# A change to a kernel

A Trainium2 kernel in raw Bass. Each change is traced through the code before it is run; then its result is given, and at the end why.

## The inputs

From the reference program:

~~~python
kernel_name = 'mk_gnn_ffn_d4_gnn_r8_38f386'
~~~

The reference program's inputs, by name, type and shape:

~~~text
x: float32 [6250, 256]
src: int32 [100000]
dst: int32 [100000]
edge_weight: float32 [100000]
L0_ffn_gate_w: float32 [256, 8]
L0_ffn_gate_b: float32 [8]
L0_ffn_w1: float32 [8, 256, 1024]
L0_ffn_b1: float32 [8, 1024]
L0_ffn_w2: float32 [8, 1024, 256]
L0_ffn_b2: float32 [8, 256]
L1_gnn_W: float32 [256, 256]
L1_gnn_a_left: float32 [8, 32]
L1_gnn_a_right: float32 [8, 32]
L1_ffn_weight: float32 [256, 256]
L1_ffn_bias: float32 [256]
L2_gnn_W: float32 [256, 256]
L2_gnn_b: float32 [256]
L2_gnn_bn_w: float32 [256]
L2_gnn_bn_b: float32 [256]
L2_ffn_gate_w: float32 [256, 8]
L2_ffn_gate_b: float32 [8]
L2_ffn_W1: float32 [8, 256, 512]
L2_ffn_b1: float32 [8, 512]
L2_ffn_W2: float32 [8, 512, 256]
L2_ffn_b2: float32 [8, 256]
L3_gnn_W_gcn: float32 [256, 64]
L3_gnn_b_gcn: float32 [64]
L3_gnn_g0: float32 [64]
L3_gnn_beta0: float32 [64]
L3_gnn_W1: float32 [64, 256]
L3_gnn_a_src1: float32 [4, 64]
L3_gnn_a_dst1: float32 [4, 64]
L3_gnn_b1: float32 [256]
L3_gnn_g1: float32 [256]
L3_gnn_beta1: float32 [256]
L3_gnn_W2: float32 [256, 256]
L3_gnn_a_src2: float32 [4, 64]
L3_gnn_a_dst2: float32 [4, 64]
L3_gnn_b2: float32 [256]
L3_gnn_g2: float32 [256]
L3_gnn_beta2: float32 [256]
L3_ffn_Wg: float32 [256, 8]
L3_ffn_bg: float32 [8]
L3_ffn_W1: float32 [8, 256, 512]
L3_ffn_b1: float32 [8, 512]
L3_ffn_W2: float32 [8, 512, 256]
L3_ffn_b2: float32 [8, 256]
~~~

## The kernel

This version passes the check below. Parts that the changes do not touch are left out, as marked.

~~~python
import numpy as np
import concourse.bass as bass
from concourse import mybir
from contextlib import ExitStack
F32 = mybir.dt.float32
BF16 = mybir.dt.bfloat16
I32 = mybir.dt.int32
ALU = mybir.AluOpType
ACT = mybir.ActivationFunctionType
AX = mybir.AxisListType
DVE, PE, ACTE, SPE = mybir.EngineType.DVE, mybir.EngineType.PE, mybir.EngineType.Activation, mybir.EngineType.SP
P = 128
N_NODES, D, N_EDGES = 6250, 256, 100000
# ... lines 14 to 17 left out
J = 14
CH = P * J
NC = -(-N_EDGES // CH)
# ... lines 21 to 25 left out
HELP_EVERY, HELP_SLOT = 4, 1
HELP_FIRST = HELP_EVERY + HELP_SLOT
HELPED = range(HELP_FIRST, NC - 1, HELP_EVERY)
HELP_LOAD = 16
# ... lines 30 to 41 left out
    def sb(self, name, shape, dt=F32):
        return self.stack.enter_context(self.nc.sbuf_tensor(f"{self.name}_{name}", shape, dt))
    def ps(self, name, shape, dt=F32):
        return self.stack.enter_context(self.nc.psum_tensor(f"{self.name}_{name}", shape, dt))
    def sem(self, name):
        self.sems.append(self.nc.alloc_semaphore(f"{self.name}_{name}"))
        return self.sems[-1]
class Chain:
    def __init__(self, eng, sem, base=0):
        self.eng, self.sem, self.base, self.n = eng, sem, base, 0
    def do(self, ins, wait=True):
        ins.then_inc(self.sem, 1)
        self.n += 1
        if wait:
            self.eng.wait_ge(self.sem, self.base + self.n)
# ... lines 57 to 63 left out
    return bass.AP(tensor=ap.tensor, offset=offset, ap=[list(d) for d in dims])
def registers(nc, engine, values, most, waited):
    if waited:
        _, loaded = nc.values_load_multi_w_load_instructions(values, engines=(engine,), min_val=0, max_val=most)
    else:
        _, loaded = nc.values_load_multi_w_load_instructions(values, engines=(engine,), min_val=0, max_val=most,
                                                             skip_runtime_bounds_check_because="the program has made them itself, in this range")
    return loaded
# ... lines 72 to 92 left out
class EdgeTables:
    BLOCKS = NC // 2
    def __init__(self, nc, g, ph, spare):
# ... lines 96 to 120 left out
        (self.blank, self.d_in, self.s_in, self.help_in, self.no_src, self.rs_done, self.ops, self.rs_t, self.rs_ready, self.hot, self.hot_used,
         self.hist_done, self.hist_ready, self.off_done, self.below_done, self.kept, self.numbers, self.listed, self.looked_up, self.low_ready, self.next_done,
         self.stored, self.tri_ready, self.firsts, self.first_done, self.cast) = (
            ph.sem(n) for n in ("edges_blank", "d_in", "s_in", "help_in", "no_src", "rs_done", "ops", "rs_t", "rs_ready", "hot", "hot_used",
                                "hist_done", "hist_ready", "off_done", "below_done", "kept", "numbers", "listed", "looked_up", "low_ready", "next_done",
                                "edges_stored", "tri_ready", "firsts", "first_done", "cast"))
    def load(self, sp):
        g, around = self.g, self.around
        dst, src, full = g.dst_dram, g.src_dram, NC - 1
        e0 = full * CH
        sp.wait_ge(self.blank, 2)
        sp.dma_start(around[:, 1:full, :], dram_view(dst, CH - 1, [[J, P], [CH, full - 1], [1, J + 2]])).then_inc(self.d_in, 16)
        sp.dma_start(around[1:P, 0, :], dram_view(dst, J - 1, [[J, P - 1], [1, J + 2]])).then_inc(self.d_in, 16)
        sp.dma_start(around[0:1, 0, 1:J + 2], dram_view(dst, 0, [[J, 1], [1, J + 1]])).then_inc(self.d_in, 16)
        sp.dma_start(around[0:LP, full, :], dram_view(dst, e0 - 1, [[J, LP], [1, J + 2]])).then_inc(self.d_in, 16)
        sp.dma_start(around[LP:LP + 1, full, 0:LR + 1], dram_view(dst, e0 + LP * J - 1, [[J, 1], [1, LR + 1]])).then_inc(self.d_in, 16)
        sp.wait_ge(self.no_src, 1)
        sp.dma_start(g.src_idx[:, 0:full * J].rearrange("p (c j) -> p c j", j=J),
                     dram_view(src, 0, [[J, P], [CH, full], [1, J]])).then_inc(self.s_in, 16)
        sp.dma_start(g.src_idx[0:LP, full * J:NC * J], dram_view(src, e0, [[J, LP], [1, J]])).then_inc(self.s_in, 16)
        sp.dma_start(g.src_idx[LP:LP + 1, full * J:full * J + LR], dram_view(src, e0 + LP * J, [[J, 1], [1, LR]])).then_inc(self.s_in, 16)
        sp.dma_start(dram_view(g.help_dram, 0, [[P, len(HELPED)], [1, P], [1, 1]]), dram_view(src, HELP_FIRST * CH + J - 1, [[HELP_EVERY * CH, len(HELPED)], [J, P], [1, 1]]), allow_slow_non_contiguous=True).then_inc(self.help_in, 16)
        sp.wait_ge(self.cast, 1)
        sp.dma_start(g.dst_blocks.rearrange("(p c) j -> p (c j)", p=P), self.dstf[:, :]).then_inc(self.kept, 16)
    def store(self, sp):
# ... lines 146 to 148 left out
        sp.wait_ge(self.help_in, 16)
# ... lines 150 to 305 left out
    def turn(self, pe):
        pe.wait_ge(self.hist_ready, 2)
        self.nc.tensor.transpose(self.p_below, self.below[:, :], self.g.ident[0:NT, 0:NT]).then_inc(self.below_done, 1)
# ... lines 309 to 321 left out
    sb = lambda n, s, d=F32: nc.keep.enter_context(nc.sbuf_tensor(n, s, d))
# ... lines 323 to 341 left out
    g.help_dram = dr("help_dram", [1, len(HELPED) * P], I32)
    g.filled = nc.alloc_semaphore("filled")
    return g
R = 4
# ... lines 346 to 373 left out
class GroupNorms:
    def __init__(self, nc, g, ph, tag="g"):
# ... lines 376 to 380 left out
        self.first, self.second = Chain(dv, self.varied), Chain(dv, self.fitted)
# ... lines 382 to 403 left out
    def wait_fit(self, eng, n):
        eng.wait_ge(self.fitted, 2 * (n + 1))
# ... lines 406 to 416 left out
class Products:
# ... lines 418 to 425 left out
    def scalar(self, ac):
# ... lines 427 to 429 left out
        def normalise(i, s):
# ... lines 431 to 433 left out
            else:
                f = self.g.agg[:, bass.ds(i, 1), 0:self.kb * kp].rearrange("p a d -> p (a d)")
# ... lines 436 to 441 left out
    def tensor(self, pe, rhs):
# ... lines 443 to 445 left out
        def turn(i, s):
            pe.wait_ge(self.normal, i + 3)
            pe.wait_ge(self.copied, i + 1)
            if kp < P:
                pe.nop(nofuse=True)
            for b in range(kb):
                last = nc.tensor.transpose(self.p_x[s][0:kp, b, :], self.xn[:, s, b * kp:(b + 1) * kp], self.g.ident[:, :])
            last.then_inc(self.turned, 1)
# ... lines 454 to 459 left out
        ahead(pe, NT, turn, multiply)
def ahead_of_all(n, first, second):
    first(0, 0)
    for i in range(n):
        if i + 1 < n:
            first(i + 1, (i + 1) % 2)
        second(i, i % 2)
LAG = 4
class FedProducts(Products):
# ... lines 469 to 471 left out
    def scalar(self, ac, before=None, behind=None):
# ... lines 473 to 493 left out
    def tensor(self, pe, rhs):
        nc = self.nc
        def turn(i, s):
            pe.wait_ge(self.normal, i + 1)
            if i >= 2:
                pe.wait_ge(self.copied, i - 1)
            for b in range(2):
                last = nc.tensor.transpose(self.p_x[s][:, b, :], self.xn[:, s, b * P:(b + 1) * P], self.g.ident[:, :])
            last.then_inc(self.turned, 1)
# ... lines 503 to 509 left out
        ahead_of_all(NT, turn, multiply)
class Combining:
    NB = 3
    def __init__(self, nc, g, ph, weights):
# ... lines 514 to 517 left out
        self.used = ph.sem("used")
        self.got = [ph.sem(f"got{s}") for s in range(self.NB)]
    def load(self, sp, n):
        if n >= self.NB:
            sp.wait_ge(self.used, self.K * GROUP * (n - self.NB + 1))
        for k in range(self.K):
            at = k * NP + n * GROUP * P
            sp.dma_start(self.row[:, n % self.NB, k, :, :], self.g.back[at:at + GROUP * P, :].rearrange("(t p) d -> p t d", p=P)).then_inc(self.got[n % self.NB], 16)
    def add(self, dv, n, u, k):
        V, i = self.nc.vector, n * GROUP + u
        if u == 0 and k == 0:
            dv.wait_ge(self.got[n % self.NB], 16 * self.K * (n // self.NB + 1))
        if k:
            dv.wait_ge(self.used, self.K * i + k)
        x, row = self.g.x[:, i, :], self.row[:, n % self.NB, k, u, :]
        if self.weights[k] is None:
            V.tensor_tensor(x, x, row, ALU.add).then_inc(self.used, 1)
        else:
            V.scalar_tensor_tensor(out=x, in0=row, scalar=self.weights[k][:, i:i + 1], in1=x, op0=ALU.mult, op1=ALU.add).then_inc(self.used, 1)
    def take_stats(self, dv, n, u):
        dv.wait_ge(self.used, self.K * (n * GROUP + u + 1))
# ... lines 539 to 563 left out
def gat_table(nc, g, name, w, a_left, a_right, heads, din, out_in, table, inject, from_x, weights=None):
    H, C, KB = heads, D // heads, -(-din // P)
    kp = min(din, P)
    cols = D + 3 * H
    with Phase(nc, name) as ph:
# ... lines 569 to 590 left out
        def in_groups(eng, body):
# ... lines 592 to 597 left out
            with eng.Fori(1, NG // 2) as i:
# ... lines 599 to 602 left out
        with nc.Block() as block:
            @block.sync
            def _(sp):
# ... lines 606 to 609 left out
                if fed:
                    for n in range(3):
                        feed.load(sp, n)
                def store(n, s):
                    if fed and n + 3 < NG:
                        feed.load(sp, n + 3)
                    sp.wait_ge(prod.taken, GROUP * n + GROUP + ahead_by)
                    sp.dma_start(table[bass.ds(n * GROUP * P, GROUP * P), :].rearrange("(t p) d -> p t d", p=P), row[:, s, :, 0:D + H]).then_inc(stored[s], 16)
# ... lines 618 to 625 left out
            def _(gp):
                nc.gpsimd.iota(who[:, :, :], [[P, 2], [-C, H]], base=0, channel_multiplier=1).then_inc(seq, 1)
                def scatter(n, s):
                    if not (isinstance(n, int) and n < 2):
                        gp.wait_ge(scattered[s], 16 * GROUP * ((n - s) // 2))
                    nc.gpsimd.tensor_copy(idx[:, s, :], g.first_edge[:, bass.ds(n * GROUP, GROUP)]).then_inc(idx_ready, 1)
# ... lines 632 to 641 left out
            def _(dv):
# ... lines 643 to 668 left out
                def room(n, s):
                    if not (isinstance(n, int) and n < 2):
# ... lines 671 to 706 left out
ATT = ("sides", "left", "forward", "carry_old", "carry", "blocked", "old", "merged", "backward", "carry_back", "blocked_back", "maximum",
# ... lines 708 to 710 left out
assert 16 % R == 0
def gather_pass(nc, g, name, table, width, heads=0, inject=None, begun=False):
    H = heads
# ... lines 714 to 716 left out
    n_att = len(ATT)
    step = {n: k + 1 for k, n in enumerate(ATT)}
    with Phase(nc, name) as ph:
        rows = ph.sb("rows", [P, R, J, W])
        hot = ph.sb("hot", [P, J, P])
        more_hot, more_near = ph.sb("more_hot", [P, 2, P]), ph.sb("more_near", [P, J])
        win = ph.sb("win", [P, W])
        moved = ph.sb("moved", [P, 2, 2 * P])
        base = ph.sb("base", [P, NT + 1])
        base_i = ph.sb("base_i", [P, NT + 1], I32)
        bank = lambda n: ph.ps(n, [P, 512])
        p_win = bank("p_win")
        p_out = [bank(f"p_out{k}") for k in range(2)]
        seq, setup_v, squared, halves, used, copied, placed, shifted, added = (
            ph.sem(n) for n in ("seq", "setup_v", "squared", "halves", "used", "copied", "placed", "shifted", "added"))
        more_near_ready, more_parts, more_used, more_copied, more_shifted, more_added = (
            ph.sem(n) for n in ("more_near_ready", "more_parts", "more_used", "more_copied", "more_shifted", "more_added"))
# ... lines 734 to 741 stand in the diff
            B = R if H == 4 else R // 2
            inj = ph.sb("inj", [P, 2, B, J, Q])
            reset = ph.sb("reset", [Q, 2, B, 2, P])
            a, b, m = ph.sb("a", [P, Q, J]), ph.sb("b", [P, H, J]), ph.sb("m", [P, H, J])
            fifth, z_top = ph.sb("fifth", [P, 3 * HJ + H]), ph.sb("z_top", [P, HJ + H])
            e = fifth[:, 0:2 * HJ + H]
            old = ph.sb("old", [1, H])
            carry = ph.sb("carry", [Q, R, P + 1])
            back = ph.sb("back", [H, P + 1])
            resets_f, resets_b = ph.sb("resets_f", [P, Q, J]), ph.sb("resets_b", [P, H, J])
            fold, minus = ph.sb("fold", [1, H]), ph.sb("minus", [1, H])
            p_turn, p_f, p_w, p_v, p_z = (bank(n) for n in ("p_turn", "p_f", "p_w", "p_v", "p_z"))
            p_1, p_3, p_2, p_4 = p_turn[0:Q, 0:P], p_turn[0:H, P:2 * P], p_turn[:, 2 * P:2 * P + Q], p_turn[:, 2 * P + Q:2 * P + Q + H]
            flat_v, flat_a = p_v[:, 0:Q * J], p_v[:, Q * J:2 * Q * J]
            v, most = (t.rearrange("p (q j) -> p q j", q=Q) for t in (flat_v, flat_a))
            z = p_z[:, 0:3 * HJ + H]
            weight = p_w[:, 0:HJ].rearrange("p (j h) -> p j h", h=H)
            att, weighed, turned, exped, factor, scaled, spread = (
                ph.sem(n) for n in ("att", "weighed", "turned", "exped", "factor", "scaled", "spread"))
            side = [ph.sem(f"side{s}") for s in range(2)]
        def turns(eng, body):
            for c in range(R):
                body(c, c)
            length = 2 * R if H else R
            with eng.Fori(0, (NC - 2 * R) // length) as i:
                for k in range(R, R + length):
                    body(length * i + k, k)
            for c in range(NC - R, NC):
                body(c, c)
        slot = lambda k: k // B % 2
        assert NC % (2 * R) == 0 and J % 2 == 0
        first_of = lambda c: isinstance(c, int) and c == 0
        last_of = lambda c: isinstance(c, int) and c == NC - 1
        def info(engine, c, k, n):
            return registers(nc, engine, g.chunk_info[0:1, bass.ds(c, 1), k:k + n].rearrange("p a k -> p (a k)"), NT - 1 if engine == DVE else P, waited=False)
# ... lines 777 to 789 stand in the diff
                def load(b, s):
                    chunks = bass.ds(b * B, B)
                    sp.dma_start(inj[:, s, :, :, :].rearrange("p c j q -> p (c j q)"),
# ... lines 793 to 825 stand in the diff
                for c in range(NC):
                    s = c % R
                    if c >= R:
                        gp.wait_ge(used, 2 * (c - R) + 4)
                    for j in range(J - 1 if c in helped else J):
                        at = c * J + j
                        gp.indirect_dma_start(rows[:, s, j, 0:width + H], None, table, bass.IndirectOffsetOnAxis(g.src_idx[:, at:at + 1], 0)).then_inc(got[s], 16)
            @block.vector
            def _(dv):
                V = nc.vector
                once = Chain(dv, setup_v)
                dv.wait_ge(seq, 1)
                once.do(V.tensor_copy(base[:, :], base_i[:, :]))
                once.do(V.memset(g.agg_wide[:, NT if begun else 0:, 0:W], 0.0))
                V.sem_inc(added, 2)
                V.sem_inc(more_added, 1)
                if H:
                    V.sem_inc(scaled, 2)
                    once.do(V.memset(p_z[:, :], 0.0))
                    once.do(V.memset(carry[:, R - 1, P:P + 1], -BIG))
# ... lines 846 to 848 left out
                def attention(c, k):
                    s = k % R
# ... lines 851 to 855 left out
                    edges = bass.ds(c * J, J)
# ... lines 857 to 859 left out
                    def start():
                        dv.wait_ge(side[slot(k)], 32 * (c // (2 * B) + 1) if isinstance(c, int) else 16 // B * (c - k) + 32 * (k // (2 * B) + 1))
                        do("sides", V.tensor_copy(v, inj[:, slot(k), k % B, :, :].rearrange("p j q -> p q j")))
# ... lines 863 to 866 left out
                        do("carry_old", V.tensor_copy(carry[:, s, 0:1], carry[:, (s - 1) % R, P:P + 1]))
# ... lines 868 to 897 left out
                def weighted(c, s, half):
                    dv.wait_ge(exped, 3 * c + 3)
                    js = slice(half * HALF, (half + 1) * HALF)
                    x = rows[:, s, js, 0:width].rearrange("p j (h c) -> p j h c", h=H)
                    V.tensor_tensor(x, x, weight[:, js, :].unsqueeze(3).to_broadcast([P, HALF, H, C]), ALU.mult).then_inc(weighed, 1)
                def add(c, tile):
                    dv.wait_ge(shifted, c + 1)
                    for k in range(2):
                        into = g.agg_wide[:, bass.ds(tile + k, 1), 0:W].rearrange("p a w -> p (a w)")
                        V.tensor_tensor(into, into, p_out[k][:, 0:W], ALU.add).then_inc(added, 1)
                    dv.wait_ge(added, 2 * c + 4)
                def keep(c, tile):
                    dv.wait_ge(factor, c + 1)
                    kept = g.agg[:, bass.ds(tile, 1), 0:D].rearrange("p a (h c) -> p (a h) c", h=H)
                    V.tensor_tensor(kept, kept, p_f[:, 0:H].unsqueeze(2).to_broadcast([P, H, C]), ALU.mult).then_inc(scaled, 1)
                    kept = g.agg[:, bass.ds(tile, 1), D:D + Q].rearrange("p a (b h) -> p (a b) h", h=H)
                    V.tensor_tensor(kept, kept, p_f[:, 0:H].unsqueeze(1).to_broadcast([P, 2, H]), ALU.mult).then_inc(scaled, 1)
                    dv.wait_ge(scaled, 2 * c + 4)
                def further(c, tile, more):
                    dv.nop(nofuse=True)
                    with dv.If(0 < more):
                        before = earlier(DVE, c)
                        with dv.Fori(0, more) as r:
                            k = nc.s_assert_within(tile + 1 + r, 1, NT - 1, skip_runtime_bounds_check_because="the loop ends at the chunk's last tile")
                            q = before + r
                            V.tensor_scalar(more_near[:, :], g.near[:, bass.ds(c * J, J)], base[:, bass.ds(r + 1, 1)], None, ALU.subtract).then_inc(more_near_ready, 1)
# ... lines 924 to 931 left out
                            for u in range(2):
                                into = g.agg_wide[:, bass.ds(k + u, 1), 0:W].rearrange("p a w -> p (a w)")
# ... lines 934 to 936 left out
                def turn(c, k):
                    s = k % R
                    dv.nop(nofuse=True)
                    tile_before, tile, more = info(DVE, c, 0, 3)
                    ahead_of = H and not last_of(c)
                    if ahead_of:
                        start, carried, backward, carried_back, exponents = attention(c + 1, k + 1)
                        start()
                    if H:
                        weighted(c, s, 0)
                    if ahead_of:
                        carried()
                    if not first_of(c):
                        add(c - 1, tile_before)
                    if H:
                        keep(c, tile)
                    if ahead_of:
                        backward()
                    if H:
                        weighted(c, s, 1)
                    further(c, tile, more)
                    dv.nop(nofuse=True)
                    if ahead_of:
                        carried_back()
                        exponents()
# ... lines 962 to 964 left out
                turns(dv, turn)
# ... lines 966 to 969 left out
            def _(ac):
                def hots(c, half):
                    ac.wait_ge(used, 2 * c + half + 1)
                    for j in range(half * HALF, (half + 1) * HALF):
                        last = nc.scalar.activation(hot[:, j, :], g.iota[:, :], ACT.Square, scale=-1.0, bias=g.near[:, bass.ds(c * J + j, 1)])
                    last.then_inc(squared, 1)
                    ac.wait_ge(squared, 2 * c + half + 1)
                    ones = hot[:, half * HALF:(half + 1) * HALF, :].rearrange("p j n -> p (j n)")
                    nc.scalar.activation(ones, ones, ACT.Relu, scale=-1.0, bias=g.ones[:, 0:1]).then_inc(halves, 1)
                def place(c, s):
                    if not (isinstance(c, int) and c < 2):
# ... lines 981 to 983 left out
                    nc.scalar.activation(moved[:, s % 2, :], g.slide[:, bass.ds(at, 2 * P)], ACT.Identity).then_inc(placed, 1)
                def resets(c):
                    if not first_of(c):
                        ac.wait_ge(att, (c - 1) * n_att + step["backward"])
                    for out, q, t in ((resets_f, Q, g.fwd_reset), (resets_b, H, g.bwd_reset)):
                        nc.scalar.activation(out[:, :, :], t[:, bass.ds(c * J, J)].unsqueeze(1).to_broadcast([P, q, J]), ACT.Identity).then_inc(spread, 1)
# ... lines 990 to 997 left out
                def copy_win(c):
                    ac.wait_ge(used, 2 * c + 4)
# ... lines 1000 to 1002 left out
                def turn(c, k):
                    s = k % R
                    hots(c, 1)
                    if not last_of(c):
                        if H and not (isinstance(c, int) and c == NC - 2):
                            resets(c + 2)
                        place(c + 1, s + 1)
                        hots(c + 1, 0)
                        if H:
                            exps(c + 1, (s + 1) % R)
                    copy_win(c)
# ... lines 1014 to 1020 left out
                turns(ac, turn)
            @block.tensor
            def _(pe):
                nc.tensor.sem_inc(used, 2)
# ... lines 1025 to 1039 left out
                def further(c, s, more):
                    pe.nop(nofuse=True)
                    with pe.If(0 < more):
# ... lines 1043 to 1048 left out
                        with pe.Fori(0, more) as r:
# ... lines 1050 to 1060 left out
                def sums(c, s, j0, j1):
                    for j in range(j0, j1):
# ... lines 1063 to 1067 left out
                        if j % HALF == HALF - 1:
                            last.then_inc(used, 1)
                def turn(c, k):
                    s = k % R
                    nxt = (s + 1) % R
                    pe.nop(nofuse=True)
                    more, = info(PE, c, 2, 1)
                    pe.wait_ge(placed, c + 1)
                    t = (lambda k: turn_of(c + 1, nxt, k)) if H and not last_of(c) else (lambda k: None)
                    if H:
                        pe.wait_ge(exped, 3 * c + 1)
                        pe.wait_ge(scaled, 2 * c + 2)
                        nc.tensor.matmul(p_f[:, 0:H], g.ones[0:1, :], g.ones[0:1, 0:H], start=True, stop=False)
                        nc.tensor.matmul(p_f[:, 0:H], moved[0:1, s % 2, 0:P], minus[0:1, :], start=False, stop=False)
                        nc.tensor.matmul(p_f[:, 0:H], moved[0:1, s % 2, 0:P], fold[0:1, :], start=False, stop=True).then_inc(factor, 1)
                    else:
                        landed(pe, c, s)
                    t(0)
                    if not first_of(c):
                        shift_before(c, s)
                    t(1)
                    further(c, s, more)
                    pe.nop(nofuse=True)
                    if not first_of(c):
                        pe.wait_ge(copied, c)
                    sums(c, s, 0, SPLIT)
                    t(2)
                    sums(c, s, SPLIT, HALF)
                    t(3)
                    sums(c, s, HALF, J)
# ... lines 1098 to 1100 left out
                turns(pe, turn)
                shift_before(NC, NC)
def c_uses(c, s, n):
    return n * (c // R + 1) if isinstance(c, int) else n // R * (c - s) + n
def linear_layer(nc, g, name, table, heads, eps, w, bias, rows):
    H, C, NG = heads, D // heads, NT // GROUP
    with Phase(nc, name) as ph:
# ... lines 1108 to 1111 left out
        first, second = GroupNorms(nc, g, ph, "a"), GroupNorms(nc, g, ph, "b")
        prod = FedProducts(nc, g, ph, D, first)
# ... lines 1114 to 1120 left out
        with nc.Block() as block:
            @block.sync
            def _(sp):
                def load(n):
                    sp.dma_start(own[:, n % 2, :, :], table[n * GROUP * P:(n + 1) * GROUP * P, 0:D].rearrange("(t p) d -> p t d", p=P)).then_inc(loaded[n % 2], 16)
# ... lines 1126 to 1158 left out
            def _(dv):
# ... lines 1160 to 1203 left out
                for n in range(-1, NG + 1):
                    for u in range(GROUP):
                        if n + 1 < NG:
# ... lines 1207 to 1212 left out
                            if u >= 3:
                                for k in ((0, 1), (2, 3), (4, 5), (6,))[u - 3]:
                                    first.tile((n + 1) * GROUP + k)
# ... lines 1216 to 1295 left out
class TableWeights:
    def __init__(self, nc, g, ph, w, a_left, a_right, heads, KB, kp):
        self.nc, self.g, self.w, self.sides, self.H, self.KB, self.kp = nc, g, w, (a_left, a_right), heads, KB, kp
        H = heads
# ... lines 1300 to 1309 left out
    def load(self, sp):
        sp.dma_start(self.w_in[0:self.kp, 0:self.KB, :], self.w.rearrange("(b p) n -> p b n", p=self.kp)).then_inc(self.w_loaded, 16)
        for side, a in enumerate(self.sides):
            for ob in range(2):
                sp.dma_start(self.acol[:, side, ob:ob + 1], dram_view(a, ob * P, [[1, P], [1, 1]])).then_inc(self.w_loaded, 16)
# ... lines 1315 to 1334 left out
        V, H, kp = self.nc.vector, self.H, self.kp
# ... lines 1336 to 1350 left out
        V, H, kp = self.nc.vector, self.H, self.kp
# ... lines 1352 to 1354 left out
def turned_norm(nc, g, name, kind, bias, gamma, beta, elu=False, heads=0, own_table=None, w=None, table_of=None, table=None, inject=None):
    BN_EPS, NB = 1e-5, 3
# ... lines 1357 to 1359 left out
    H = heads
# ... lines 1361 to 1370 left out
    with Phase(nc, name) as ph:
# ... lines 1372 to 1381 left out
        if gat:
# ... lines 1383 to 1385 left out
            seq, prod, fixed = (ph.sem(n) for n in ("seq", "prod", "fixed"))
            loaded = [ph.sem(f"loaded{s}") for s in range(NB)]
            heads_of = lambda t: t.rearrange("p a (h c) -> p a h c", h=H)
        if gcn:
            summed, fixed = ph.sem("summed"), ph.sem("fixed")
# ... lines 1391 to 1415 left out
        with nc.Block() as block:
# ... lines 1417 to 1466 left out
            def _(pe):
                mm = nc.tensor.matmul
                def turn(q):
                    if not lin:
                        pe.wait_ge(fixed, q + 1)
                    if gat:
                        pe.wait_ge(prod, q + 1)
                    if q >= 2:
                        pe.wait_ge(copied if lin else evicted, q - 1)
                    for t in tiles(q):
                        u = t - q * QT
                        for b in range(FB):
                            to, tile, part = p_t[q % 2][b][0:kp, u * P:(u + 1) * P], g.agg[:, t, b * kp:(b + 1) * kp], slice(b * kp, (b + 1) * kp)
                            if gat:
                                mm(to, tile, g.ident[:, :], start=True, stop=False)
                                last = mm(to, own[:, q % NB, u, part], g.ident[:, :], start=False, stop=True)
                            else:
                                last = nc.tensor.transpose(to, tile, g.ident[:, :])
                    last.then_inc(turned, 1)
# ... lines 1486 to 1533 left out
            def _(ac):
# ... lines 1535 to 1548 left out
                A.activation(std[0:kp, :], var[0:kp, :], ACT.Sqrt, scale=1.0 / N_NODES, bias=eps[0:kp, 0:1]).then_inc(rooted, 1)
# ... lines 1550 to 1564 left out
            def _(dv):
# ... lines 1566 to 1583 left out
                for q in range(NQ):
                    if gat:
                        V.tensor_tensor(heads_of(sums(q)), heads_of(sums(q)), inv[:, span(q), :].unsqueeze(3).to_broadcast([P, len(tiles(q)), H, C]), ALU.mult).then_inc(fixed, 1)
                    if gcn:
# ... lines 1588 to 1590 left out
                        V.tensor_tensor(h, h, g.dinv[:, span(q)].unsqueeze(2).to_broadcast([P, len(tiles(q)), kp]), ALU.mult).then_inc(fixed, 1)
# ... lines 1592 to 1715 left out
    sb = lambda n, s, d=F32: nc.keep.enter_context(nc.sbuf_tensor(n, s, d))
# ... lines 1717 to 1741 left out
def pipeline(eng, n, stages, unroll=2, peeled=0, before=None):
# ... lines 1743 to 1761 left out
def front(nc, g, name, w, bias, top2, softmax, prefetch, room_known=None):
    K, NG = 1 + top2, NT // GROUP
    NB = 5 if top2 else NG
    with Phase(nc, name) as ph:
# ... lines 1766 to 1775 left out
        first, second, later, eq, tmp, place, over = (group(n) for n in ("first", "second", "later", "eq", "tmp", "place", "over"))
# ... lines 1777 to 1781 left out
        ids_i, ids = ph.sb("ids_i", [P, NT], I32), ph.sb("ids", [P, NT])
# ... lines 1783 to 1805 left out
        with nc.Block() as block:
# ... lines 1807 to 1838 left out
            def _(ac):
# ... lines 1840 to 1844 left out
                def name_rows(n):
                    if n == 0:
                        ac.wait_ge(ops, 1)
                    nc.scalar.activation(row[:, n % NB, :, D:D + 1].rearrange("p t a -> p (t a)"), ids[:, tiles_of(n)], ACT.Identity).then_inc(named, 1)
# ... lines 1849 to 1875 left out
            def _(pe):
                mm = nc.tensor.matmul
                def turn(t):
                    n, u = divmod(t, GROUP)
                    pe.wait_ge(normal, t + 1)
                    if t >= 2:
                        pe.wait_ge(copied, t - 1)
                    for k in range(2):
                        last = nc.tensor.transpose(p_x[t % 2][:, k, :], row[:, n % NB, u, k * P:(k + 1) * P], g.ident[:, :])
                    last.then_inc(turned, 1)
# ... lines 1886 to 1990 left out
def front_by_tile(nc, g, name, w, bias, softmax, prefetch):
    K, NG, NR, NV = 2, NT // GROUP, 8, 2
    with Phase(nc, name) as ph:
# ... lines 1994 to 2002 left out
        first, second, later, eq, em = (group(n) for n in ("first", "second", "later", "eq", "em"))
# ... lines 2004 to 2031 left out
        with nc.Block() as block:
# ... lines 2033 to 2085 left out
            def _(pe):
                mm = nc.tensor.matmul
                def turn(t):
                    pe.wait_ge(normal, t + 1)
                    if t >= 2:
                        pe.wait_ge(copied, t - 1)
                    for k in range(2):
                        last = nc.tensor.transpose(p_x[t % 2][:, k, :], row[:, t % NR, k * P:(k + 1) * P], g.ident[:, :])
                    last.then_inc(turned, 1)
# ... lines 2095 to 2228 left out
def clear_first(eng, g, zero, sem):
    n = 0
    for e in range(E):
        eng.dma_start(dram_view(g.expert_rows, e * REGION * RW, [[ROOM // P * RW, P], [1, ROOM // P * RW]]), zero[:, 0:ROOM // P * RW]).then_inc(sem, 16)
        n += 1
    part = BACK // P * D // 7
    for q in range(7):
        eng.dma_start(dram_view(g.back, q * part, [[BACK // P * D, P], [1, part]]), zero[:, 0:part]).then_inc(sem, 16)
        n += 1
    return n
class RoomWeights:
    def __init__(self, nc, own, w1, b1, w2, b2):
        sb = lambda n, s: own.enter_context(nc.sbuf_tensor(f"e0_{n}", s, F32))
# ... lines 2242 to 2248 left out
    def load(self, eng, e, s):
        one = bass.ds(e, 1)
        eng.dma_start(self.w1s[:, s, :, :], self.w1[one, :, :].rearrange("e (k p) f -> p (e k) f", p=P)).then_inc(self.w_in[s], 16)
        eng.dma_start(self.w2s[:, s, :, :], self.w2[one, :, :].rearrange("e (b p) d -> p (e b) d", p=P)).then_inc(self.w_in[s], 16)
        eng.dma_start(self.b2s[:, s, :], self.b2[one, :].to_broadcast([P, D])).then_inc(self.w_in[s], 16)
    def first_two(self, eng, placed):
        eng.dma_start(self.b1r[:, :], self.b1.rearrange("e (b p) -> (e b) p", p=P)).then_inc(self.b_in, 16)
# ... lines 2256 to 2258 left out
class TileWeights:
    def __init__(self, nc, g, own, w1, b1, w2, b2):
        name = f"e2_{nc.next_id()}"
        sb = lambda n, s: own.enter_context(nc.sbuf_tensor(f"{name}_{n}", s, F32))
# ... lines 2263 to 2270 left out
    def load(self, eng, placed):
        F = self.F
        eng.dma_start(self.b1r[:, :], self.b1.rearrange("e (b p) -> (e b) p", p=P)).then_inc(self.b_in, 16)
        for e in range(E):
            if e > 0:
                placed(min(e, NT // GROUP - 1))
            one = slice(e, e + 1)
            eng.dma_start(self.w1s[:, e, :].rearrange("p (k f) -> p k f", k=2), self.w1[one, :, :].rearrange("e (k p) f -> p (e k) f", p=P)).then_inc(self.w_in, 16)
            eng.dma_start(self.w2s[:, e, :].rearrange("p (b d) -> p b d", b=self.HB), self.w2[one, :, :].rearrange("e (b p) d -> p (e b) d", p=P)).then_inc(self.w_in, 16)
def experts_by_room(nc, g, name, wt):
# ... lines 2281 to 2285 left out
    with Phase(nc, name) as ph:
# ... lines 2287 to 2313 left out
        with nc.Block() as block:
            @block.sync
            def _(sp):
                def rows(e):
                    sp.dma_start(xin[:, :, :], g.expert_rows[bass.ds(e * REGION, ROOM), :].rearrange("(t p) d -> p t d", p=P)).then_inc(x_in, 16)
# ... lines 2319 to 2336 left out
            def _(pe):
# ... lines 2338 to 2340 left out
                def turn(e, t):
                    if t == 0:
                        pe.wait_ge(x_in, 16 * (e + 1))
                    if not (starting(e) and t < 2):
                        pe.wait_ge(copied, RT * e + t - 1)
                    for k in range(2):
                        last = nc.tensor.transpose(p_x[t % 2][:, k, :], xin[:, t, k * P:(k + 1) * P], g.ident[:, :])
                    last.then_inc(turned, 1)
# ... lines 2349 to 2385 left out
            def _(gp):
# ... lines 2387 to 2390 left out
                def number(e, s):
# ... lines 2392 to 2396 left out
                    G.tensor_tensor(place[:, :], own[:, s, :, 0], g.pen[:, bass.ds(e * RT, RT)], ALU.add).then_inc(summed, 1)
# ... lines 2398 to 2420 left out
            def _(ac):
# ... lines 2422 to 2434 left out
                def expert(e, s):
                    if not starting(e):
                        ac.wait_ge(down, RT * e)
                    for b in range(HB):
                        for h, cols in enumerate(HALVES):
# ... lines 2440 to 2442 left out
                            nc.scalar.activation(ht[:, b, cols], p_h[u % 2][:, 0:cols.stop - cols.start], ACT.Relu, bias=b1t[:, bass.ds(e * HB + b, 1)]).then_inc(hidden, 1)
# ... lines 2444 to 2453 left out
            def _(dv):
# ... lines 2455 to 2466 left out
                def clean(e, t):
# ... lines 2468 to 2472 left out
                    for k in range(3):
# ... lines 2474 to 2478 left out
                        fixed = V.copy_predicated(r, bad[:, :], fill[:, k, :])
                        if k < 2:
                            step.do(fixed)
                        else:
                            fixed.then_inc(made, 1)
# ... lines 2484 to 2503 left out
def experts_by_tile(nc, g, name, wt):
    F, HB = wt.F, wt.HB
    w1s, w2s, w_in = wt.w1s, wt.w2s, wt.w_in
    with Phase(nc, name) as ph:
# ... lines 2508 to 2523 left out
        def experts(eng, engine):
            loaded = []
            def before(t, steps):
                eng.nop(nofuse=True)
                loaded[:] = registers(nc, engine, g.tile_expert[0:1, bass.ds(t + AHEAD, steps + 2)], E - 1, waited=False)
            return before, lambda place: bass.ds(loaded[place], 1)
        with nc.Block() as block:
# ... lines 2531 to 2552 left out
            def _(pe):
# ... lines 2554 to 2558 left out
                def turn(i, s, at):
                    pe.wait_ge(x_in[s], uses(i, s))
                    pe.wait_ge(copied, i + 1)
                    for k in range(2):
                        last = nc.tensor.transpose(p_x[s % 2][:, k, :], xin[:, s, k * P:(k + 1) * P], g.ident[:, :])
                    last.then_inc(turned, 1)
                def first(i, s, at):
# ... lines 2566 to 2614 left out
def combine(nc, g, name, weights, measured=False, out=None):
    K, NG, NB = len(weights), NT // GROUP, 3
    with Phase(nc, name) as ph:
        row = ph.sb("row", [P, NB, K, GROUP, D])
        norms = Norms(nc, g, ph) if measured else None
        used, stored = ph.sem("used"), ph.sem("stored")
        got = [ph.sem(f"got{s}") for s in range(NB)]
        plain = weights[0] is None
        per = K * (1 if plain else GROUP)
        with nc.Block() as block:
            @block.sync
            def _(sp):
                for n in range(NG):
                    if n >= NB:
                        sp.wait_ge(used, per * (n - NB + 1))
                    for k in range(K):
                        at = k * NP + n * GROUP * P
                        sp.dma_start(row[:, n % NB, k, :, :], g.back[at:at + GROUP * P, :].rearrange("(t p) d -> p t d", p=P)).then_inc(got[n % NB], 16)
            @block.scalar
            def _(ac):
                if measured:
                    norms.scalar(ac)
                if out is not None:
                    for n in range(NG):
                        ac.wait_ge(used, per * (n + 1))
                        at, full = n * GROUP * P, GROUP if n < NG - 1 else GROUP - 1
                        ac.dma_start(out[at:at + full * P, :].rearrange("(t p) d -> p t d", p=P), g.x[:, n * GROUP:n * GROUP + full, :]).then_inc(stored, 16)
                    ac.dma_start(out[(NT - 1) * P:N_NODES, :], g.x[0:LAST, NT - 1, :]).then_inc(stored, 16)
                    ac.wait_ge(stored, 16 * (NG + 1))
            @block.vector
            def _(dv):
                V = nc.vector
                done = 0
                for n in range(NG):
                    dv.wait_ge(got[n % NB], 16 * K * (n // NB + 1))
                    for k in range(K):
                        if plain:
                            x = g.x[:, n * GROUP:(n + 1) * GROUP, :]
                            if k > 0:
                                dv.wait_ge(used, done)
                            V.tensor_tensor(x, x, row[:, n % NB, k, :, :], ALU.add).then_inc(used, 1)
                            done += 1
                        else:
                            for u in range(GROUP):
                                i = n * GROUP + u
                                x = g.x[:, i, :]
                                if k > 0:
                                    dv.wait_ge(used, done - GROUP + 1)
                                V.scalar_tensor_tensor(out=x, in0=row[:, n % NB, k, u, :], scalar=weights[k][:, i:i + 1], in1=x, op0=ALU.mult, op1=ALU.add).then_inc(used, 1)
                                done += 1
                    if measured:
                        dv.wait_ge(used, done)
# ... lines 2667 to 2670 left out
                dv.wait_ge(used, done)
def setup4(nc, g):
    sb = lambda n, s, d=F32: nc.keep.enter_context(nc.sbuf_tensor(n, s, d))
# ... lines 2674 to 2704 left out
LG = 7
# ... lines 2706 to 2714 left out
def rotations(nc, g):
    with Phase(nc, "rot") as ph:
# ... lines 2717 to 2720 left out
        srcf, inside, late, half, sin, tmp, tmp2, keyed = (wide(k) for k in range(8))
# ... lines 2722 to 2727 left out
        ids, got = ph.sb("ids", [P, LG], I32), ph.sb("got", [P, LG, 4])
# ... lines 2729 to 2749 left out
        before, after = ph.sb("before", [P, P]), ph.sb("after", [P, P])
        own, around = ph.sb("own", [P, VAR]), ph.sb("around", [P, UB, 2 * VAR])
        sel, coefs = ph.sb("sel", [P, 3, P]), ph.sb("coefs", [P, 3, P])
        last, none = ph.sb("last", [P, 3]), ph.sb("none", [P, 3])
# ... lines 2754 to 2788 left out
        with nc.Block() as block:
            @block.sync
            def _(sp):
# ... lines 2792 to 2798 left out
                with sp.Fori(0, n) as q:
                    sp.wait_ge(e_read_done, q + 1)
                    for dram, tile in ((g.dst_dram, e_dst_i), (g.src_dram, e_src_i), (g.w_dram, e_w)):
                        sp.dma_start(tile[0:PB, :], dram[bass.ds(q * EB, EB)].rearrange("(p t) -> p t", t=TB)).then_inc(e_in_dma, 16)
                sp.wait_ge(sized, 2)
                total = sp.value_load(sizes[0:1, 3:4], min_val=0, max_val=N_EDGES)
                sp.dma_start(g.steps[bass.ds(total, UB), :], inert[:, :]).then_inc(padded, 16)
                sp.dma_start(g.x[:, 0:NT - 1, :], g.x_dram[0:(NT - 1) * P, :].rearrange("(t p) d -> p t d", p=P)).then_inc(x_in, 16)
                sp.dma_start(g.x[0:LAST, NT - 1, :], g.x_dram[(NT - 1) * P:N_NODES, :]).then_inc(x_in, 16)
# ... lines 2808 to 2829 left out
            def _(gp):
# ... lines 2831 to 2860 left out
                with gp.Fori(0, n) as i:
                    G.tensor_copy(ids[:, :], edge[:, bass.ds(i * LG, LG)]).then_inc(ids_ready, 1)
                    gp.wait_ge(ids_ready, i + 1)
                    gp.nop(nofuse=True)
                    for k in range(LG):
                        gp.indirect_dma_start(got[:, k, :], None, g.late_records, bass.IndirectOffsetOnAxis(ids[:, k:k + 1], 0)).then_inc(fetched, 16)
                    gp.wait_ge(fetched, 16 * LG * (i + 1))
                    gp.nop(nofuse=True)
                    G.tensor_copy(all_got[:, bass.ds(i * LG, LG), :], got[:, :, :]).then_inc(moved_on, 1)
# ... lines 2870 to 2875 left out
            def _(dv):
# ... lines 2877 to 3009 left out
                z.do(V.tensor_scalar(rec[:, 0:TP, 0], half, -2.0, None, ALU.mult), wait=False)
# ... lines 3011 to 3126 left out
            def _(ac):
# ... lines 3128 to 3138 left out
                A.activation(half, w[:, :], ACT.Sin, scale=0.5).then_inc(l_sq, 1)
                ac.wait_ge(l_sq, 1)
                A.activation(half, half, ACT.Square).then_inc(l_waves, 1)
# ... lines 3142 to 3235 left out
        sb = lambda n, s, d=F32: own.enter_context(nc.sbuf_tensor(n, s, d))
# ... lines 3237 to 3270 left out
~~~

## The check

Each version is built for the chip and then run in the instruction-level simulator with its race detector on. The run must end, and the outputs must be finite and agree with the reference within bounds. A version can fail by a data race, a semaphore race, a deadlock, NaN or inf, wrong values, a read of memory that it has not written, or a refusal by the build. The simulator fills memory that was never written with NaN and refuses most reads of bytes that still belong to an earlier tile.

## Change 1, to the kernel above

~~~diff
--- before.py
+++ after.py
@@ -734,8 +734,9 @@
         got = [ph.sem(f"got{s}") for s in range(R)]
         helped = HELPED if not H else range(0)
         if helped:
-            help_in, handed = ph.sem("help_in"), ph.sem("handed")
-            help_idx = ph.sb("help_idx", [1, len(HELPED), P], I32)
+            handed = ph.sem("handed")
+            help_in = [ph.sem(f"help_in{b}") for b in range(2)]
+            help_idx = ph.sb("help_idx", [1, 2, P], I32)
             stage = ph.sb("stage", [P, 2, width + H])
             staged = [ph.sem(f"staged{b}") for b in range(2)]
         if H:
@@ -777,13 +778,11 @@
         def earlier(engine, c):
             return registers(nc, engine, g.further_from[0:1, bass.ds(c, 1)], NT - 1, waited=True)[0]
         def landed(eng, c, s):
-            fixed = isinstance(c, int)
-            if not helped or s != HELP_SLOT or fixed and c < helped.start:
+            if not helped or s != HELP_SLOT or isinstance(c, int) and c < HELP_FIRST:
                 eng.wait_ge(got[s], c_uses(c, s, 16 * J))
             else:
-                first = helped.start - HELP_EVERY - s
-                eng.wait_ge(got[s], 16 * J + 16 * first // R + 16 * (J - 1) // R * (c - s))
-                eng.wait_ge(handed, 16 // R * (c - s) - 16 * first // R)
+                eng.wait_ge(got[s], 16 * J + 16 * (J - 1) // R * (c - s))
+                eng.wait_ge(handed, 16 // R * (c - s))
         with nc.Block() as block:
             @block.sync
             def _(sp):
@@ -793,33 +792,54 @@
                                  inject.rearrange("(p e) q -> p (e q)", p=P)[:, bass.ds(b * (B * J * Q), B * J * Q)]).then_inc(side[s], 16)
                     sp.dma_start(reset[:, s, :, :, :].rearrange("q c a p -> q (c a p)"),
                                  g.resets_dram[chunks, :, :].rearrange("(o c) a p -> o (c a p)", o=1).to_broadcast([Q, B * 2 * P])).then_inc(side[s], 16)
-                if H:
-                    for s in range(2):
-                        load(s, s)
-                    with sp.Fori(0, NC // (2 * B) - 1) as i:
-                        for s in range(2):
-                            sp.wait_ge(used, 2 * (2 * B * i + B * s + B - 1) + 4)
-                            load(2 * i + 2 + s, s)
-                def fetch(q, b):
-                    for r in range(0, P, HELP_LOAD):
-                        ids = registers(nc, SPE, help_idx[0:1, bass.ds(q, 1), r:r + HELP_LOAD].rearrange("p a k -> p (a k)"), N_NODES - 1, waited=False)
+                def names(q, b):
+                    sp.dma_start(help_idx[:, b, :], g.help_dram[:, bass.ds(q * P, P)]).then_inc(help_in[b], 16)
+                def fetch(b, half):
+                    for r in range(half * (P // 2), (half + 1) * (P // 2), HELP_LOAD):
+                        ids = registers(nc, SPE, help_idx[0:1, b, r:r + HELP_LOAD], N_NODES - 1, waited=False)
                         for k in range(HELP_LOAD):
                             sp.dma_start(stage[r + k:r + k + 1, b, :], table[bass.ds(ids[k], 1), 0:width + H]).then_inc(staged[b], 16)
                 def hand(q, b):
                     sp.wait_ge(staged[b], 16 * P * ((q - b) // 2 + 1))
-                    sp.wait_ge(used, 2 * (HELP_EVERY * q + helped.start - R) + 4)
+                    sp.wait_ge(used, 2 * (R * q + HELP_FIRST - R) + 4)
                     sp.dma_start(rows[:, HELP_SLOT, J - 1, 0:width + H], stage[:, b, :]).then_inc(handed, 16)
+                def sides(b, s):
+                    sp.wait_ge(used, 2 * (B * b + B - 1) + 4)
+                    load(b + 2, s)
+                def turn(q, b, last=False):
+                    first = isinstance(q, int) and q == 0
+                    sp.wait_ge(help_in[b], 16 * ((q - b) // 2 + 1))
+                    sp.nop(nofuse=True)
+                    if not last:
+                        names(q + 1, 1 - b)
+                    fetch(b, 0)
+                    if H == 8:
+                        sides(0, 0) if first else sides(2 * q - 1, 1)
+                    elif H and not first:
+                        sides(q - 1, 1 - b)
+                    fetch(b, 1)
+                    if H == 8 and not first:
+                        sides(2 * q, 0)
+                    hand(q, b)
                 if helped:
-                    sp.dma_start(help_idx[:, :, :].rearrange("o q p -> o (q p)"), g.help_dram).then_inc(help_in, 16)
-                    sp.wait_ge(help_in, 16)
-                    sp.nop(nofuse=True)
-                    with sp.Fori(0, len(helped) // 2) as i:
-                        for b in range(2):
-                            fetch(2 * i + b, b)
-                            hand(2 * i + b, b)
-                    if len(helped) % 2:
-                        fetch(len(helped) - 1, 0)
-                        hand(len(helped) - 1, 0)
+                    names(0, 0)
+                if H:
+                    for s in range(2):
+                        load(s, s)
+                if helped:
+                    turn(0, 0)
+                    with sp.Fori(0, (len(helped) - 2) // 2) as i:
+                        turn(2 * i + 1, 1)
+                        turn(2 * i + 2, 0)
+                    for q in range(1 + (len(helped) - 2) // 2 * 2, len(helped)):
+                        turn(q, q % 2, q == len(helped) - 1)
+                    if H:
+                        for b in range((len(helped) - 1) * R // B + (H == 8), NC // B - 2):
+                            sides(b, b % 2)
+                elif H:
+                    with sp.Fori(0, NC // (2 * B) - 1) as i:
+                        for s in range(2):
+                            sides(2 * i + s, s)
             @block.gpsimd
             def _(gp):
                 nc.gpsimd.iota(base_i[:, :], [[P, NT + 1]], base=0, channel_multiplier=0).then_inc(seq, 1)
~~~

### Trace

1. The diff, in order.
 - Hunk 1: the single `help_in` semaphore becomes a list of two. `help_idx` shrinks from `[1, 13, P]` to `[1, 2, P]`. `helped = HELPED if not H else range(0)` is a context line and stays.
 - Hunk 2: `landed` is rewritten with `HELP_FIRST`; it touches `got[s]` and `handed`.
 - Hunk 3: on the sync engine, the loads for H are regrouped as `sides`. `names` streams one row of `g.help_dram` per helped chunk into `help_idx[:, b, :]`. `fetch` is split in halves, `turn` strings these together, and the loop over q is peeled at both ends.

2. Constants. CH = 128·14 = 1792 and NC = ⌈100000/1792⌉ = 56. HELPED is range(5, 55, 4), i.e. 5, 9, …, 53, so 13 chunks, with R = 4 and J = 14. Since `helped` is empty whenever H is non-zero, every `H` arm inside `turn` and inside `if helped:` is dead: `turn` runs only with H = 0. `B`, `load`'s buffers and `side` exist only with H, and nothing on the H = 0 path evaluates them.

3. The H path. `if H: load(s, s)` for s = 0, 1 remains. Then `elif H` runs `sides(2 * i + s, s)`, which waits `used >= 2*(B*(2i+s)+B-1)+4` and calls `load(2i+s+2, s)`. The old text waited `2 * (2 * B * i + B * s + B - 1) + 4` and loaded `2 * i + 2 + s`. With B = 4, i = 0, s = 1 both give 2·7+4 = 18 and block 3. The trip count `NC // (2 * B) - 1` is the same. No change there.

4. `landed`. The old `first = helped.start - HELP_EVERY - s` is 5−4−1 = 0 for s = 1, so its terms vanish. New values:
 - c = 5: got[1] ≥ 224 + 52·4 = 432, against 14 gathers for chunk 1 and 13 for chunk 5, (14+13)·16 = 432; handed ≥ 4·4 = 16.
 - c = 29: 224 + 52·28 = 1680 = 16·(14+13·7); handed ≥ 112, seven hands.
 - c = 53: 224 + 52·52 = 2928 = 16·(14+13·13); handed ≥ 208 = 16·13.
 c = 1 is an int below 5 and takes the plain wait of 224. Counts agree, and exactly as many hands as chunks are issued if the loop covers q = 0…12.

5. Does the peeled loop cover q once each, with right parity? `turn(0, 0)`; `Fori(0, (13-2)//2)` is 5 trips giving (1, b=1), (2, b=0), …, (9, 1), (10, 0). The tail range starts at 1 + 5·2 = 11: `turn(11, 1, False)` then `turn(12, 0, True)`. All thirteen are covered, b = q mod 2, and only q = 12 skips the prefetch.

6. Are the names in place before they are read? `names(0, 0)` is issued first; `turn(q)` issues `names(q + 1, 1 - b)`, so names run 0…12. The largest DRAM column is 12·128+127 = 1663, the last of `[1, 13 * P]`. Inside the loop the largest prefetch is q+1 = 11, in bounds. The waits on `help_in[b]`, `16 * ((q - b) // 2 + 1)`:
 - q = 0: 16, after the first increment of slot 0.
 - q = 1: 16 on slot 1.
 - q = 10: 96 on slot 0, names 0, 2, 4, 6, 8, 10, six DMAs.
 - q = 12: 112, seven DMAs.
 Each is the full count. The Trainium skill's DMA page warns that two DMAs in flight on one semaphore can fill each other's count; here `names(q+2)` into a slot is issued in turn q+1, after turn q waited for `names(q)`, so one is in flight per semaphore. `sp.nop(nofuse=True)` stands between that wait and the register loads, so the wait is not moved past them.

7. Can `names(q + 1, 1 - b)` overwrite indices that `fetch` of q−1 still needs? The ids went into registers, and the row DMAs took those registers. `hand(q - 1, 1 - b)` waited `staged[1-b]` for 16·128 per use, so all 128 of those DMAs had completed, hence every load had delivered, before turn q begins. The write lands in the other 512 bytes than the ones `fetch(b, …)` reads in turn q. This closes without leaning on queue order.

8. The bytes of `g.help_dram` come from the edge phase, under its own `help_in` semaphore, with `sp.wait_ge(self.help_in, 16)` in `store`. The later phase read the same tensor before; only the slice changes. Shapes: destination `help_idx[:, b, :]` is [1, 128] and source `[:, bass.ds(q * P, P)]` is [1, 128], both I32, so no cast is asked of a sync-engine DMA.

9. `fetch` halves: rows 0, 16, 32, 48 and then 64, 80, 96, 112; 8 groups of 16 cover all 128 partitions of `stage`. `help_idx[0:1, b, r:r + HELP_LOAD]` is [1, 16], the shape `registers` received earlier after its rearrange. The number of `fetch` bodies in program text goes from 3 to 5, using the same load-then-use pattern with short-lived ids.

10. Is `stage[:, b]` still being read by `hand(q - 2)` when `fetch` of q refills it? `hand(q - 1)` waits `used >= 2*(4(q-1)+1)+4`. For q = 2 that is 2·5+4 = 14, which is chunk 5 finished (2 to start, then 2 per chunk: 2+2·6 = 14). Chunk 5's second-half sums need `handed >= 16`, the completion of `hand(0)` from stage 0. So `fetch` of q = 2 is ordered after that read. For q = 12, `hand(11)` waits 2·45+4 = 94, chunk 45, which is helped q = 10 in stage 0. Closed.

11. `rows[:, 1, 13]`: `hand(q)` waits until chunk 4q+1, the slot's earlier tenant, is finished: q = 0 waits 6 (chunk 1), q = 12 waits 102 (chunk 49) before chunk 53's row. Gpsimd skips j = 13 for helped chunks, so no second writer appears.

12. Could the sync engine stall? `turn(q)` waits only on its own earlier `names`, its own `staged`, and PE progress on chunk 4q+1, which needs `hand(q-1)`, issued earlier. No cycle. Space: `help_idx` falls from 6656 to 1024 bytes per partition. Semaphores rise by one in a phase that has none of the H semaphores.

13. Weighing. For H the emitted work is the same; for H = 0 the helper's indices are merely streamed in two slots. The riskiest new access is the prefetch write into `help_idx[:, 1 - b, :]`, closed by `sp.wait_ge(staged[b], 16 * P * ((q - b) // 2 + 1))` in the preceding `hand`. The forecast is a pass.

Verdict before the run: it passes the check (chance of passing: 94 in 100).

### Result

The version passed the check. It also gave the right result on a Trainium2 chip.

## Why change 1 passed

A near version deadlocked:

~~~text
DeadlockException: Deadlock detected!
simulate(): machine quiescent with 5 timeline(s) still parked — deadlock:
  The program has branches, so an instruction said to be still to come may never run.
  Core 0: SP is stuck at I-23285 (EventSemaphore, just before kernel.py:69): g2p_20494_help_in0 (Sem120) is 96 and must be >= 112. Everything found on this core that adds to it has run; SP I-21430 (DMACopy, kernel.py:796) is the last in program order.
[cut]
~~~

From that version to this one:

~~~diff
--- before.py
+++ after.py
@@ -832,5 +832,5 @@
                         turn(2 * i + 1, 1)
                         turn(2 * i + 2, 0)
-                    for q in range(len(helped) - 2 + len(helped) % 2, len(helped)):
+                    for q in range(1 + (len(helped) - 2) // 2 * 2, len(helped)):
                         turn(q, q % 2, q == len(helped) - 1)
                     if H:
~~~

The easiest place to break is the tail of the peeled loop, because each `turn(q)` also issues the index DMA for q + 1. With 13 helped chunks, `turn(0, 0)` and five trips of `sp.Fori(0, (len(helped) - 2) // 2)` cover q = 0 to 10. The passing line `range(1 + (len(helped) - 2) // 2 * 2, len(helped))` starts at 11, so q = 11 and q = 12 both run and `names(12, 0)` is issued from turn 11.

The near version's `range(len(helped) - 2 + len(helped) % 2, len(helped))` starts at 13 - 2 + 1 = 12, so turn 11 is skipped. Slot 0 then gets only names 0, 2, 4, 6, 8 and 10, which is 6 · 16 = 96, while turn 12 waits for 16 · (12 // 2 + 1) = 112. The message says exactly that: `help_in0` "is 96 and must be >= 112", and everything that adds to it has run.

The deciding rule comes from the code and is confirmed by the message: each q must run once, since it feeds the next. The slot reuse itself is ordered by the `staged` wait in `hand` and by the `used` count.

The trace in hindsight. The forecast was right. Step 5 decided it: it counted q = 0 to 10, then 11 and 12, which is the very count the near version gets wrong. Step 6 added the `help_in` totals, 96 at q = 10 and 112 at q = 12, the same two numbers as in the message. The other counts recompute: 432, 1680 and 2928 in step 4, 14 and 94 in step 10, 6 and 102 in step 11, 6656 against 1024 bytes in step 12. The final step named the prefetch overwrite as the riskiest access, not the tail range; the run with the race detector on and the correct chip result raise no doubt about that overwrite.

To carry over. When a loop is peeled and each turn prefetches for the next, list every q that the peeled head, the loop and the tail run for the actual count, and recount the semaphore total that the last turn waits for.
